# A change to a kernel

A Trainium2 kernel in raw Bass. Each change is traced through the code before it is run; then its result is given, and at the end why.

## The kernel

This version passes the check below.

~~~python
from contextlib import ExitStack
import concourse.bass as bass
from concourse import mybir
ALU = mybir.AluOpType
ACT = mybir.ActivationFunctionType
F32 = mybir.dt.float32
F32R = mybir.dt.float32r
I32 = mybir.dt.int32
P = 128
def cin_tower(nc, dense_ctx, ids, tables, W_top1, b_top1, W_top2, b_top2, W_top3,
              filter_0, filter_1, eye, fold_scale, out):
    B, D_CTX = dense_ctx.shape
    F = ids.shape[1]
    D = tables[0].shape[1]
    N = filter_0.shape[2]
    H1 = W_top1.shape[1]
    H2 = W_top2.shape[1]
    BT = B // P
    DC = 4
    C = DC * P
    CPB = D // DC
    CHUNKS = BT * CPB
    ROWS = F + 16
    KT = 4
    TILES = DC * CHUNKS
    HB = C // N
    DQ = (4, 3, 4, 3)
    DQ_LAST = (3, 3, 3, 3)
    A_CHUNK, D_CHUNK = DC * F // HB - sum(DQ), sum(DQ)
    A_MOST = F // HB - min(DQ)
    LAG = 3
    RD, RA = 3, 2
    PR = 4
    EARLY = 3 * F // 4
    EARLY_NEXT = 22
    GATHER_CHUNKS = 20
    assert (F, D, N, B % P, DC) == (32, 32, 128, 0, 4)
    xt = nc.dram_tensor("xt_scratch", (CHUNKS, ROWS, C), F32).ap()
    w0_mm = nc.dram_tensor("w0_second_index_twice", (F, 2 * F, N), F32).ap()
    w0_hh = nc.dram_tensor("w0_first_index_twice", (2 * F, F, N), F32).ap()
    CH = ROWS * C
    with ExitStack() as ctx:
        def sb(name, shape, dt=F32):
            return ctx.enter_context(nc.sbuf_tensor(name, shape, dt))
        def psum(name, shape):
            return ctx.enter_context(nc.psum_tensor(name, shape, F32))
        def sem(name):
            return ctx.enter_context(nc.semaphore(name))
        acc0 = psum("acc0", [P, C])
        prod = psum("prod", [P, C])
        xm_ps = psum("xm_ps", [P, C])
        yd = psum("yd", [P, RD, C])
        ya = psum("ya", [P, RA, C])
        identity = sb("identity", [P, P])
        halves = sb("halves", [P, 1])
        idx = sb("idx", [P, BT, F], I32)
        emb = sb("emb", [P, BT, F * D])
        emb_sorted = sb("emb_sorted", [P, CPB, F * DC])
        xt_stage = sb("xt_stage", [P, CPB, P])
        xb = sb("xb", [P, KT, C])
        xm = sb("xm", [P, C])
        x16 = sb("x16", [3 * F, 2, C])
        hi = sb("hi", [P, 2, C], F32R)
        lo = sb("lo", [P, 2, C], F32R)
        small = sb("small", [3 * F, C])
        small_split = sb("small_split", [3 * F, C], F32R)
        prev_hi = sb("prev_hi", [P, 3, C], F32R)
        prev_lo = sb("prev_lo", [P, 3, C], F32R)
        w1_hi = sb("w1_hi", [P, F, N], F32R)
        w1_lo = sb("w1_lo", [P, F, N], F32R)
        scaled = sb("scaled", [P, PR, A_MOST * C])
        scaled_flat = scaled[:].rearrange("p r c -> p (r c)")
        w1_raw = scaled_flat[:, 0:F * N].rearrange("p (h n) -> p h n", h=F)
        w0_a, w0_b = (scaled_flat[:, F * N + KT * N * r:F * N + KT * N * (r + 1)].rearrange("p (t n) -> p t n", t=KT)
                      for r in range(2))
        w16 = scaled_flat[0:3 * F, (F + 2 * KT) * N:(F + 2 * KT + 1) * N]
        quarter = sb("quarter", [P, 2, C])
        part = sb("part", [P, PR, 2, N])
        acc = sb("acc", [P, 2, 2, N])
        w0_hi = sb("w0_hi", [P, KT, N], F32R)
        w0_lo = sb("w0_lo", [P, KT, N], F32R)
        w16_split = sb("w16_split", [3 * F, N], F32R)
        sum0 = sb("sum0", [P, 2, C])
        half_sum = sb("half_sum", [P, 2 * P])
        pooled0 = sb("pooled0", [P, BT, P])
        pooled1_b = sb("pooled1_b", [P, BT, P])
        pooled1 = sb("pooled1", [P, BT, P])
        ctx_in = sb("ctx_in", [P, BT, D_CTX])
        ctx_t = sb("ctx_t", [D_CTX, B])
        ctx_share = sb("ctx_share", [P, H1 // P, B])
        wt1_sb = sb("wt1_sb", [P, 2, H1])
        wt1_ctx = sb("wt1_ctx", [D_CTX, H1])
        wt2_sb = sb("wt2_sb", [P, H1 // P, H2])
        wt3_sb = sb("wt3_sb", [P, H2 // P])
        bt1_sb = sb("bt1_sb", [P, H1 // P])
        bt2_sb = sb("bt2_sb", [P, H2 // P])
        tower_ps = [prod[:], xm_ps[:], ya[:, 0, :], ya[:, 1, :]]
        h1 = scaled[:, 0, 0:4 * C].rearrange("p (q c) -> p q c", q=4)
        h1_sum = scaled[:, 1, 0:4 * C].rearrange("p (q c) -> p q c", q=4)
        h2 = xb[:, 0:H2 // P, :]
        y = small[0:1, :]
        ids_loaded = sem("ids_loaded")
        later_ids_loaded = sem("later_ids_loaded")
        consts_loaded = sem("consts_loaded")
        w0_doubled = sem("w0_doubled")
        w0_loaded = sem("w0_loaded")
        w1_loaded = sem("w1_loaded")
        tower_loaded = sem("tower_loaded")
        w0_folded = sem("w0_folded")
        w_hi_ready = sem("w_hi_ready")
        w_lo_ready = sem("w_lo_ready")
        gathered_first = sem("gathered_first")
        gathered = [sem(f"gathered_{t}") for t in range(BT)]
        sorted_d = sem("sorted_d")
        xt_first_written = sem("xt_first_written")
        xt_written = sem("xt_written")
        xm_loaded = sem("xm_loaded")
        xb_loaded = [sem(f"xb_loaded_{r}") for r in range(2)]
        x16_loaded = sem("x16_loaded")
        xm_in_psum = sem("xm_in_psum")
        product_ready = sem("product_ready")
        hi_ready = sem("hi_ready")
        lo_ready = sem("lo_ready")
        split_used = sem("split_used")
        small_ready = sem("small_ready")
        small_hi_ready = sem("small_hi_ready")
        small_lo_ready = sem("small_lo_ready")
        l0_done = sem("l0_done")
        prev_hi_ready = sem("prev_hi_ready")
        prev_lo_ready = sem("prev_lo_ready")
        summed0 = sem("summed0")
        a_ready = sem("a_ready")
        a_used = sem("a_used")
        d_ready = sem("d_ready")
        halved = [sem(f"halved_{r}") for r in range(PR)]
        quartered = sem("quartered")
        last_added = sem("last_added")
        part_ready = sem("part_ready")
        chained = sem("chained")
        summed1 = sem("summed1")
        folded0 = sem("folded0")
        pooled1_turned = sem("pooled1_turned")
        pooled1_ready = sem("pooled1_ready")
        ctx_turned = sem("ctx_turned")
        ctx_ready = sem("ctx_ready")
        ctx_mm = sem("ctx_mm")
        ctx_share_ready = sem("ctx_share_ready")
        tower_sum = sem("tower_sum")
        tower_mm = sem("tower_mm")
        tower_relu = sem("tower_relu")
        y_ready = sem("y_ready")
        y_written = sem("y_written")
        TURN_LEAD = 3
        TURNS = ((1, 2), (2, 2))
        SORT_PARTS = 4
        def turning(c):
            return c + TURN_LEAD in [bt * CPB for bt in range(1, BT)]
        def turns_before(c):
            return 2 * (1 + sum(1 for bt in range(1, BT) if bt * CPB - TURN_LEAD < c))
        def dq(tile):
            return DQ_LAST[tile % DC] if tile >= TILES - DC else DQ[tile % DC]
        def aq(tile):
            return F // HB - dq(tile)
        def a_number(c, q, j):
            n = turns_before(c) + A_CHUNK * c + sum(aq(DC * c + t) for t in range(q)) + j
            if turning(c):
                n += sum(1 for at in TURNS if at <= (q, j))
            return n
        def turn_number(bt, half_of):
            return half_of if bt == 0 else a_number(bt * CPB - TURN_LEAD, *TURNS[half_of]) - 1
        D_BANKS = [(tile, j) for tile in range(TILES) for j in range(dq(tile))]
        def d_number(tile, j):
            return sum(dq(t) for t in range(tile)) + j
        def chain_base(tile):
            return HB * d_number(tile, 0) + tile + 2 * (tile == TILES)
        def quarters(tile):
            return tile + sum(aq(t) - 4 for t in range(tile))
        def scale_of(tile, h):
            c, q = tile // DC, tile % DC
            at = h * D + DC * (c % CPB) + q
            return emb[:, c // CPB, at:at + 1]
        def dram(tensor, offset, dims):
            return bass.AP(tensor.tensor, offset, dims)
        block = ctx.enter_context(nc.Block())
        @block.sync
        def _(sp):
            sp.dma_start(idx[:, 0, :], ids[0:P, :]).then_inc(ids_loaded, 16)
            sp.dma_start(identity[:], eye).then_inc(consts_loaded, 16)
            sp.dma_start(halves[:], fold_scale).then_inc(consts_loaded, 16)
            sp.dma_start(ctx_in[:], dense_ctx.rearrange("(t p) f -> p t f", p=P)).then_inc(consts_loaded, 16)
            sp.dma_start(idx[:, 1:BT, :], ids[P:B, :].rearrange("(t p) f -> p t f", p=P)).then_inc(later_ids_loaded, 16)
            for h in range(0, F, HB):
                sp.dma_start(w1_raw[:, h:h + HB, :], dram(filter_1, h * N * N, [[N, P], [N * N, HB], [1, N]])).then_inc(
                    w1_loaded, 16)
            def write_xt(bt, start, stop, done=xt_written):
                at = (bt * CPB + start) * CH
                piece = xt_stage[:, start:stop, :]
                sp.dma_start(dram(xt, at, [[P, P], [CH, stop - start], [1, P]]), piece).then_inc(done, 16)
                sp.dma_start(dram(xt, at + F * C, [[P, 64], [CH, stop - start], [1, P]]), piece[0:64]).then_inc(done, 16)
            def load_xm(c):
                if c > 0:
                    sp.wait_ge(xm_in_psum, c)
                sp.dma_start(xm[:], dram(xt, c * CH, [[C, F], [0, 4], [1, C]])).then_inc(xm_loaded, 16)
            def load_xb(c, r):
                if c > 0:
                    sp.wait_ge(product_ready, KT * (c - 1) + 2 * r + 2)
                sp.dma_start(xb[:, 2 * r:2 * r + 2, :], dram(xt, c * CH + 2 * C * r, [[C, F], [KT * C, 4], [1, 2 * C]])
                             ).then_inc(xb_loaded[r], 16)
            def load_x16(c):
                if c > 0:
                    sp.wait_ge(small_ready, c)
                for s in range(2):
                    sp.dma_start(x16[:, s, :], dram(xt, c * CH + 16 * C * s, [[0, 3], [C, F], [1, C]])).then_inc(
                        x16_loaded, 16)
            def load_l0(c):
                load_xm(c)
                load_xb(c, 0)
                load_x16(c)
                load_xb(c, 1)
            sp.wait_ge(a_used, 1)
            write_xt(0, 0, 2, xt_first_written)
            sp.wait_ge(xt_first_written, 32)
            load_l0(0)
            load_l0(1)
            sp.wait_ge(a_used, 2)
            write_xt(0, 2, 4)
            write_xt(0, 4, CPB)
            sp.wait_ge(xt_written, 64)
            for c in range(2, CHUNKS):
                bt = c // CPB
                if c % CPB == 0:
                    sp.wait_ge(a_used, turn_number(bt, 1) + 1)
                    write_xt(bt, 0, 4)
                    write_xt(bt, 4, CPB)
                    sp.wait_ge(xt_written, 64 * (bt + 1))
                load_l0(c)
            sp.wait_ge(y_ready, 1)
            sp.dma_start(out.rearrange("b o -> o b"), y).then_inc(y_written, 16)
            sp.wait_ge(y_written, 16)
        @block.gpsimd
        def _(pool):
            def gather(bt, f, done):
                pool.indirect_dma_start(
                    emb[:, bt, D * f:D * (f + 1)], None, tables[f],
                    bass.IndirectOffsetOnAxis(ap=idx[:, bt, f:f + 1], axis=0)).then_inc(done, 16)
            pool.wait_ge(ids_loaded, 16)
            for f in range(EARLY):
                gather(0, f, gathered_first)
            for f in range(EARLY, F):
                gather(0, f, gathered[0])
            pool.wait_ge(later_ids_loaded, 16)
            for f in range(EARLY_NEXT):
                gather(1, f, gathered[1])
            def halve(tile):
                pool.wait_ge(a_used, a_number(tile // DC, tile % DC, 3) + 1)
                piece = scaled[:, tile % PR, :]
                pool.dma_start(piece[:, 0:2 * C], piece[:, 2 * C:4 * C], accum_op=ALU.add).then_inc(halved[tile % PR], 16)
            def sum_up(tile):
                piece, four = scaled[:, tile % PR, :], quarter[:, tile % 2, :]
                if tile > 1:
                    pool.wait_ge(part_ready, tile - 1)
                pool.wait_ge(halved[tile % PR], 16 * (tile // PR + 1))
                pool.tensor_tensor(four, piece[:, 0:C], piece[:, C:2 * C], ALU.add).then_inc(quartered, 1)
                pool.wait_ge(quartered, quarters(tile) + 1)
                if aq(tile) == 5:
                    pool.wait_ge(a_used, a_number(tile // DC, tile % DC, 4) + 1)
                    pool.tensor_tensor(four, four, piece[:, 4 * C:5 * C], ALU.add).then_inc(quartered, 1)
                    pool.wait_ge(quartered, quarters(tile) + 2)
                if tile >= PR:
                    pool.wait_ge(chained, chain_base(tile - PR) + 2)
                pool.tensor_tensor(part[:, tile % PR].rearrange("p i n -> p (i n)"), four[:, 0:2 * N], four[:, 2 * N:4 * N],
                                   ALU.add).then_inc(part_ready, 1)
            def sum_last():
                tile = TILES - 1
                piece, four = scaled[:, tile % PR, :], quarter[:, tile % 2, :]
                pool.wait_ge(part_ready, tile - 1)
                for j in range(1, aq(tile)):
                    pool.wait_ge(a_used, a_number(tile // DC, tile % DC, j) + 1)
                    before = piece[:, 0:C] if j == 1 else four
                    if j > 1:
                        pool.wait_ge(last_added, j - 1)
                    pool.tensor_tensor(four, before, piece[:, C * j:C * (j + 1)], ALU.add).then_inc(last_added, 1)
                    if j == 2:
                        sum_up(tile - 1)
                pool.wait_ge(last_added, aq(tile) - 1)
                pool.tensor_tensor(part[:, tile % PR].rearrange("p i n -> p (i n)"), four[:, 0:2 * N], four[:, 2 * N:4 * N],
                                   ALU.add).then_inc(part_ready, 1)
            def fold0(bt):
                pool.wait_ge(summed0, CPB * (bt + 1))
                pool.tensor_tensor(half_sum[:], sum0[:, bt % 2, 0:2 * P], sum0[:, bt % 2, 2 * P:C], ALU.add).then_inc(folded0, 1)
                pool.wait_ge(folded0, 2 * bt + 1)
                pool.tensor_tensor(pooled0[:, bt, :], half_sum[:, 0:P], half_sum[:, P:2 * P], ALU.add).then_inc(folded0, 1)
            def small_product(c):
                pool.wait_ge(x16_loaded, 32 * (c + 1))
                pool.wait_ge(small_lo_ready, c)
                pool.tensor_tensor(small[:], x16[:, 0, :], x16[:, 1, :], ALU.mult).then_inc(small_ready, 1)
            def small_low(c):
                pool.wait_ge(small_hi_ready, c + 1)
                low_third = small_split[0:F]
                pool.tensor_tensor(low_third, small[0:F], low_third.bitcast(F32), ALU.subtract).then_inc(small_lo_ready, 1)
            later = [(bt, f) for bt in range(1, BT) for f in range(F)][EARLY_NEXT:]
            per_tile = [len(later) * k // (DC * GATHER_CHUNKS) for k in range(DC * GATHER_CHUNKS + 1)]
            small_product(1)
            for c in range(CHUNKS):
                if c + 1 < CHUNKS:
                    small_low(c + 1)
                for q in range(DC):
                    if DC * c + q == TILES - 1:
                        sum_last()
                        continue
                    halve(DC * c + q)
                    if c + q > 0:
                        sum_up(DC * c + q - 1)
                    if c < GATHER_CHUNKS:
                        for bt, f in later[per_tile[DC * c + q]:per_tile[DC * c + q + 1]]:
                            gather(bt, f, gathered[bt])
                    if q == 1 and GATHER_CHUNKS <= c < CHUNKS - 2:
                        small_product(c + 2)
                    if q == 1 and c % CPB == CPB - 1:
                        fold0(c // CPB)
        @block.scalar
        def _(act):
            for r in range(2):
                act.dma_start(dram(w0_mm, r * F * N, [[2 * F * N, F], [1, F * N]]),
                              dram(filter_0, 0, [[F * N, F], [1, F * N]])).then_inc(w0_doubled, 16)
                act.dma_start(dram(w0_hh, r * F * F * N, [[F * N, F], [1, F * N]]),
                              dram(filter_0, 0, [[F * N, F], [1, F * N]])).then_inc(w0_doubled, 16)
            act.wait_ge(w0_doubled, 64)
            act.dma_start(w0_a, dram(w0_mm, 0, [[(2 * F + 1) * N, F], [KT * N, 4], [1, KT * N]])).then_inc(
                w0_loaded, 16)
            for t in range(KT):
                act.dma_start(w0_b[:, t, :], dram(w0_hh, t * F * N, [[(F + 1) * N, F], [KT * F * N, 4], [1, N]])
                              ).then_inc(w0_loaded, 16)
            for r in range(3):
                act.dma_start(w16[F * r:F * (r + 1)], dram(w0_mm, 16 * N, [[(2 * F + 1) * N, F], [1, N]])).then_inc(
                    w0_loaded, 16)
            act.dma_start(wt1_sb[:], W_top1[0:2 * P, :].rearrange("(t p) n -> p t n", p=P)).then_inc(tower_loaded, 16)
            act.dma_start(wt1_ctx[:], W_top1[2 * N:2 * N + D_CTX, :]).then_inc(tower_loaded, 16)
            act.dma_start(wt2_sb[:], W_top2.rearrange("(t p) n -> p t n", p=P)).then_inc(tower_loaded, 16)
            with nc.allow_non_contiguous_dma(reason="a few hundred words, once"):
                act.dma_start(wt3_sb[:], W_top3.rearrange("(t p) n -> p (t n)", p=P)).then_inc(tower_loaded, 16)
                act.dma_start(bt1_sb[:], b_top1.rearrange("(t p) -> p t", p=P)).then_inc(tower_loaded, 16)
                act.dma_start(bt2_sb[:], b_top2.rearrange("(t p) -> p t", p=P)).then_inc(tower_loaded, 16)
            act.wait_ge(w0_loaded, 16 * (KT + 4))
            act.activation(w16_split[:], w16, ACT.Copy).then_inc(w_hi_ready, 1)
            act.wait_ge(w0_folded, 2)
            act.activation(w0_hi[:], w0_a, ACT.Copy).then_inc(w_hi_ready, 1)
            act.wait_ge(ctx_turned, 1)
            act.activation(ctx_t[:], acc0[0:D_CTX, :], ACT.Copy).then_inc(ctx_ready, 1)
            act.wait_ge(w1_loaded, 16 * (F // HB))
            for s in range(2):
                act.activation(w1_hi[:, s * F // 2:(s + 1) * F // 2, :], w1_raw[:, s * F // 2:(s + 1) * F // 2, :],
                               ACT.Copy).then_inc(w_hi_ready, 1)
            def copy_ctx_share(q):
                act.wait_ge(ctx_mm, q + 1)
                act.activation(ctx_share[:, q, :], yd[:, q % 2, :], ACT.Identity,
                               bias=bt1_sb[:, q:q + 1]).then_inc(ctx_share_ready, 1)
            act.wait_ge(tower_loaded, 16 * 6)
            for q in range(H1 // P):
                copy_ctx_share(q)
            def sort_d(bt, fields):
                act.activation(emb_sorted[:, :, DC * fields.start:DC * fields.stop].rearrange("b g (h d) -> b g h d", d=DC),
                               emb[:, bt, D * fields.start:D * fields.stop].rearrange("b (h g d) -> b g h d", g=CPB, d=DC),
                               ACT.Copy).then_inc(sorted_d, 1)
            def stage_xt(bt, half_of):
                n = turn_number(bt, half_of)
                act.wait_ge(a_ready, n + 1)
                if bt > 0 and half_of == 0:
                    act.wait_ge(xt_written, 64 * bt)
                act.activation(xt_stage[:, 4 * half_of:4 * half_of + 4, :], ya[:, n % RA, :], ACT.Copy).then_inc(a_used, 1)
            def copy_xm(c):
                act.wait_ge(xm_loaded, 16 * (c + 1))
                if c > 0:
                    act.wait_ge(product_ready, KT * c)
                act.activation(xm_ps[:], xm[:], ACT.Copy).then_inc(xm_in_psum, 1)
            def split_high(c, k):
                n = KT * c + k
                act.wait_ge(product_ready, n + 1)
                if n > 1:
                    act.wait_ge(split_used, n - 1)
                act.activation(hi[:, n % 2, :], prod[:], ACT.Copy).then_inc(hi_ready, 1)
            def small_high(c):
                act.wait_ge(small_ready, c + 1)
                if c > 0:
                    act.wait_ge(l0_done, c)
                act.activation(small_split[:], small[:], ACT.Copy).then_inc(small_hi_ready, 1)
            def prev_high(c):
                act.wait_ge(l0_done, c + 1)
                if c > 2:
                    act.wait_ge(d_ready, D_CHUNK * (c - 2))
                act.activation(prev_hi[:, c % 3, :], acc0[:], ACT.Relu).then_inc(prev_hi_ready, 1)
            def scale_bank(c, q, j):
                n, tile = a_number(c, q, j), DC * c + q
                act.wait_ge(a_ready, n + 1)
                if j == 0 and tile >= PR:
                    act.wait_ge(part_ready, tile - PR + 1)
                for i in range(HB):
                    op = act.activation(scaled[:, tile % PR, C * j + N * i:C * j + N * (i + 1)],
                                        ya[:, n % RA, N * i:N * (i + 1)], ACT.Copy,
                                        scale=scale_of(tile, HB * (dq(tile) + j) + i))
                op.then_inc(a_used, 1)
            act.wait_ge(gathered_first, 16 * EARLY)
            sort_d(0, slice(0, EARLY))
            act.wait_ge(gathered[0], 16 * (F - EARLY))
            sort_d(0, slice(EARLY, F))
            stage_xt(0, 0)
            stage_xt(0, 1)
            copy_xm(0)
            split_high(0, 0)
            small_high(0)
            for k in range(1, KT):
                split_high(0, k)
            prev_high(0)
            for c in range(CHUNKS):
                for q in range(DC):
                    for j in range(aq(DC * c + q)):
                        if turning(c) and (q, j) in TURNS:
                            stage_xt((c + TURN_LEAD) // CPB, TURNS.index((q, j)))
                        scale_bank(c, q, j)
                        if turning(c) and q == 0 and j < SORT_PARTS:
                            bt = (c + TURN_LEAD) // CPB
                            if j == 0:
                                act.wait_ge(gathered[bt], 16 * F)
                            sort_d(bt, slice(F * j // SORT_PARTS, F * (j + 1) // SORT_PARTS))
                        if (c, q) == (0, 0):
                            if j == 0:
                                copy_xm(1)
                            if j == 1:
                                split_high(1, 0)
                            if j == 2:
                                split_high(1, 1)
                            if j == 3:
                                small_high(1)
                        elif j == 0 and (q < 3 and c + 1 < CHUNKS):
                            split_high(c + 1, q + 1)
                        if j == 0 and (q == 3 and c + 2 < CHUNKS):
                            split_high(c + 2, 0)
                        if (q, j) == (3, 1) and c + 1 < CHUNKS:
                            prev_high(c + 1)
                        if c + 2 < CHUNKS:
                            if (q, j) == (2, 2):
                                copy_xm(c + 2)
                            if (q, j) == (3, 3):
                                small_high(c + 2)
            for s, bts in enumerate((slice(0, BT - 1), slice(BT - 1, BT))):
                act.wait_ge(pooled1_turned, s + 1)
                act.activation(pooled1[:, bts], acc0[:, P * bts.start:P * bts.stop].rearrange("p (t b) -> p t b", b=P),
                               ACT.Copy).then_inc(pooled1_ready, 1)
            for q in range(H1 // P):
                act.wait_ge(tower_sum, q + 1)
                act.activation(h1[:, q, :], h1_sum[:, q, :], ACT.Relu).then_inc(tower_relu, 1)
            act.wait_ge(tower_mm, H1 // P + H2 // P)
            for q in range(H2 // P):
                act.activation(h2[:, q, :], yd[:, q, :], ACT.Relu,
                               bias=bt2_sb[:, q:q + 1]).then_inc(tower_relu, 1)
            act.wait_ge(tower_mm, H1 // P + H2 // P + 1)
            act.activation(y, acc0[0:1, :], ACT.Copy).then_inc(y_ready, 1)
        @block.vector
        def _(dve):
            dve.wait_ge(consts_loaded, 48)
            dve.wait_ge(w0_loaded, 16 * (4 + KT))
            dve.tensor_tensor(w0_a, w0_a, w0_b, ALU.add).then_inc(w0_folded, 1)
            dve.wait_ge(w0_folded, 1)
            dve.tensor_scalar(w0_a[:, 0, :], w0_a[:, 0, :], halves[:, 0:1], None, ALU.mult).then_inc(w0_folded, 1)
            dve.wait_ge(w_hi_ready, 2)
            dve.tensor_tensor(w0_lo[:], w0_a, w0_hi[:].bitcast(F32), ALU.subtract).then_inc(w_lo_ready, 1)
            low_third = w16_split[2 * F:3 * F]
            dve.tensor_tensor(low_third, w16[2 * F:3 * F], low_third.bitcast(F32), ALU.subtract).then_inc(w_lo_ready, 1)
            for s in range(2):
                dve.wait_ge(w_hi_ready, 3 + s)
                fields = slice(s * F // 2, (s + 1) * F // 2)
                dve.tensor_tensor(w1_lo[:, fields, :], w1_raw[:, fields, :], w1_hi[:, fields, :].bitcast(F32),
                                  ALU.subtract).then_inc(w_lo_ready, 1)
            def product(c, k):
                n = KT * c + k
                if k == 0:
                    dve.wait_ge(xm_in_psum, c + 1)
                if k % 2 == 0:
                    dve.wait_ge(xb_loaded[k // 2], 16 * (c + 1))
                if n > 0:
                    dve.wait_ge(lo_ready, n)
                dve.tensor_tensor(prod[:], xb[:, k, :], xm_ps[:], ALU.mult).then_inc(product_ready, 1)
            def split_low(c, k):
                n = KT * c + k
                dve.wait_ge(hi_ready, n + 1)
                dve.tensor_tensor(lo[:, n % 2, :], prod[:], hi[:, n % 2, :].bitcast(F32), ALU.subtract).then_inc(lo_ready, 1)
            def prev_low(c):
                dve.wait_ge(prev_hi_ready, c + 1)
                dve.scalar_tensor_tensor(prev_lo[:, c % 3, :], acc0[:], 0.0, prev_hi[:, c % 3, :].bitcast(F32),
                                         ALU.max, ALU.subtract).then_inc(prev_lo_ready, 1)
            def add_to_sum0(c):
                bt = c // CPB
                total = sum0[:, bt % 2, :]
                if c % CPB == 0:
                    if bt > 1:
                        dve.wait_ge(folded0, 2 * bt - 2)
                    dve.tensor_scalar(total, acc0[:], 0.0, None, ALU.max).then_inc(summed0, 1)
                else:
                    dve.wait_ge(summed0, c)
                    dve.scalar_tensor_tensor(total, acc0[:], 0.0, total, ALU.max, ALU.add).then_inc(summed0, 1)
            def first_small():
                dve.wait_ge(x16_loaded, 32)
                dve.tensor_tensor(small[:], x16[:, 0, :], x16[:, 1, :], ALU.mult).then_inc(small_ready, 1)
                dve.wait_ge(small_hi_ready, 1)
                low_third = small_split[0:F]
                dve.tensor_tensor(low_third, small[0:F], low_third.bitcast(F32), ALU.subtract).then_inc(small_lo_ready, 1)
            def small_product(c):
                dve.wait_ge(x16_loaded, 32 * (c + 1))
                dve.wait_ge(small_lo_ready, c)
                dve.tensor_tensor(small[:], x16[:, 0, :], x16[:, 1, :], ALU.mult).then_inc(small_ready, 1)
            def add_bank(tile, j):
                n, base, last = d_number(tile, j), chain_base(tile), dq(tile) - 1
                dve.wait_ge(d_ready, n + 1)
                if j == 0:
                    if tile < TILES - 1:
                        dve.wait_ge(part_ready, tile + 1)
                    if tile > 1:
                        dve.wait_ge(chained, chain_base(tile - 1))
                for i in range(HB):
                    y_part, chain = yd[:, n % RD, N * i:N * (i + 1)], acc[:, tile % 2, i % 2, :]
                    before = part[:, tile % PR, i, :] if (j == 0 and i < 2) else chain
                    after = y_part if (j, i) == (last, HB - 1) else chain
                    if j > 0 or i > 1:
                        dve.wait_ge(chained, base + HB * j + i - 1)
                    if tile == TILES - 1 and j == 0 and i < 2:
                        dve.tensor_scalar(after, y_part, scale_of(tile, i), None, ALU.mult).then_inc(chained, 1)
                    else:
                        dve.scalar_tensor_tensor(after, y_part, scale_of(tile, HB * j + i), before,
                                                 ALU.mult, ALU.add).then_inc(chained, 1)
            def end_of_chains(tile):
                last = dq(tile) - 1
                return yd[:, d_number(tile, last) % RD, N * (HB - 1):N * HB]
            def join_chains(tile):
                total = end_of_chains(tile)
                base = chain_base(tile) + HB * dq(tile)
                dve.wait_ge(chained, base)
                dve.tensor_tensor(total, total, acc[:, tile % 2, 0, :], ALU.add).then_inc(chained, 1)
                if tile == TILES - 1:
                    dve.wait_ge(part_ready, TILES)
                    for i in range(2):
                        dve.wait_ge(chained, base + 1 + i)
                        dve.tensor_tensor(total, total, part[:, tile % PR, i, :], ALU.add).then_inc(chained, 1)
            def add_to_sum1(tile):
                bt = tile // (DC * CPB)
                dve.wait_ge(chained, chain_base(tile + 1))
                if tile % (DC * CPB) == 0:
                    dve.tensor_scalar(pooled1_b[:, bt, :], end_of_chains(tile), 0.0, None, ALU.max).then_inc(summed1, 1)
                else:
                    dve.wait_ge(summed1, tile)
                    dve.scalar_tensor_tensor(pooled1_b[:, bt, :], end_of_chains(tile), 0.0, pooled1_b[:, bt, :],
                                             ALU.max, ALU.add).then_inc(summed1, 1)
            product(0, 0)
            first_small()
            for k in range(KT):
                split_low(0, k)
                if k + 1 < KT:
                    product(0, k + 1)
            prev_low(0)
            add_to_sum0(0)
            product(1, 0)
            split_low(1, 0)
            product(1, 1)
            for c in range(CHUNKS + 1):
                for q in range(DC):
                    tile = DC * c + q - LAG
                    if tile >= TILES:
                        break
                    for j in range(dq(tile)):
                        if tile >= 0:
                            add_bank(tile, j)
                            if j == dq(tile) - 1:
                                join_chains(tile)
                        if j == 0 and (q < 3 and c + 1 < CHUNKS):
                            split_low(c + 1, q + 1)
                        if j == 0 and (q == 3 and c + 2 < CHUNKS):
                            split_low(c + 2, 0)
                        if j == 2 and (q < 2 and c + 1 < CHUNKS):
                            product(c + 1, q + 2)
                        if j == 2 and (q >= 2 and c + 2 < CHUNKS):
                            product(c + 2, q - 2)
                        if (q, j) == (2, 1) and c < GATHER_CHUNKS:
                            small_product(c + 2)
                        if (q, j) == (3, 1) and c + 1 < CHUNKS:
                            prev_low(c + 1)
                            add_to_sum0(c + 1)
                        if tile >= 0 and j == dq(tile) - 1:
                            add_to_sum1(tile)
            dve.wait_ge(ctx_share_ready, H1 // P)
            for q in range(H1 // P):
                dve.wait_ge(tower_mm, q + 1)
                dve.tensor_tensor(h1_sum[:, q, :], tower_ps[q], ctx_share[:, q, :], ALU.add).then_inc(tower_sum, 1)
        @block.tensor
        def _(pe):
            pe.wait_ge(consts_loaded, 48)
            for t in range(BT):
                turn = pe.transpose(acc0[0:D_CTX, P * t:P * (t + 1)], ctx_in[:, t, :], identity[:])
            turn.then_inc(ctx_turned, 1)
            pe.wait_ge(ctx_ready, 1)
            pe.wait_ge(tower_loaded, 16 * 6)
            for q in range(H1 // P):
                if q > 1:
                    pe.wait_ge(ctx_share_ready, q - 1)
                pe.matmul(yd[:, q % 2, :], wt1_ctx[:, P * q:P * (q + 1)], ctx_t[:], start=True,
                          stop=True).then_inc(ctx_mm, 1)
            def three_passes(dst, v_hi, v_lo, m_hi, m_lo, start, stop):
                pe.matmul(dst, v_hi, m_hi, start=start, stop=False)
                pe.matmul(dst, v_hi, m_lo, start=False, stop=False)
                return pe.matmul(dst, v_lo, m_hi, start=False, stop=stop)
            def turn_x(bt, half_of):
                n = turn_number(bt, half_of)
                if n >= RA:
                    pe.wait_ge(a_used, n - RA + 1)
                for q in range(4):
                    turn = pe.transpose(ya[:, n % RA, P * q:P * (q + 1)], emb_sorted[:, 4 * half_of + q, :], identity[:])
                turn.then_inc(a_ready, 1)
            def layer0(c, k):
                n = KT * c + k
                if k == 0 and c > 0:
                    pe.wait_ge(prev_hi_ready, c)
                    pe.wait_ge(summed0, c)
                pe.wait_ge(lo_ready, n + 1)
                three_passes(acc0[:], w0_hi[:, k, :], w0_lo[:, k, :], hi[:, n % 2, :], lo[:, n % 2, :],
                             k == 0, False).then_inc(split_used, 1)
            def layer0_rest(c):
                pe.wait_ge(small_lo_ready, c + 1)
                pe.matmul(acc0[:], w16_split[:], small_split[:], start=False, stop=True).then_inc(l0_done, 1)
            def bank(dst, c, q, fields):
                cols = slice(P * q, P * (q + 1))
                return three_passes(dst, prev_hi[:, c % 3, cols], prev_lo[:, c % 3, cols], w1_hi[:, fields, :],
                                    w1_lo[:, fields, :], True, True)
            def tower_pooled0(q):
                pe.matmul(tower_ps[q], wt1_sb[:, 0, P * q:P * (q + 1)], pooled0[:], start=True, stop=False)
            def bank_a(c, q, j):
                n, first = a_number(c, q, j), HB * (dq(DC * c + q) + j)
                pe.wait_ge(a_used, n - RA + 1)
                bank(ya[:, n % RA, :], c, q, slice(first, first + HB)).then_inc(a_ready, 1)
            def bank_d(tile, j):
                n = d_number(tile, j)
                if n >= RD:
                    before, k = D_BANKS[n - RD]
                    if k == dq(before) - 1:
                        pe.wait_ge(summed1, before + 1)
                    else:
                        pe.wait_ge(chained, chain_base(before) + HB * (k + 1))
                bank(yd[:, n % RD, :], tile // DC, tile % DC, slice(HB * j, HB * (j + 1))).then_inc(d_ready, 1)
            pe.wait_ge(sorted_d, 2)
            turn_x(0, 0)
            turn_x(0, 1)
            pe.wait_ge(w_lo_ready, 2)
            for k in range(KT):
                layer0(0, k)
            layer0_rest(0)
            pe.wait_ge(w_lo_ready, 4)
            pe.wait_ge(ctx_share_ready, H1 // P)
            for c in range(CHUNKS + 1):
                if c < CHUNKS:
                    pe.wait_ge(prev_hi_ready, c + 1)
                    pe.wait_ge(prev_lo_ready, c + 1)
                for q in range(DC):
                    tile = DC * c + q - LAG
                    if tile >= TILES:
                        break
                    for j in range(max(aq(DC * c + q), dq(tile))):
                        if turning(c) and (q, j) in TURNS:
                            bt = (c + TURN_LEAD) // CPB
                            pe.wait_ge(sorted_d, 2 + SORT_PARTS * bt)
                            turn_x(bt, TURNS.index((q, j)))
                        if c < CHUNKS and j < aq(DC * c + q):
                            bank_a(c, q, j)
                        if tile >= 0 and j < dq(tile):
                            bank_d(tile, j)
                    if (c, q) == (0, 0):
                        layer0(1, 0)
                    if q < 3 and c + 1 < CHUNKS:
                        layer0(c + 1, q + 1)
                        if q == 2:
                            layer0_rest(c + 1)
                    if q == 3 and c + 2 < CHUNKS:
                        layer0(c + 2, 0)
                    if DC * c + q == TILES - 1:
                        pe.wait_ge(folded0, 2 * BT)
                        tower_pooled0(0)
                        tower_pooled0(1)
                    if DC * c + q == TILES:
                        pe.wait_ge(a_used, a_number(CHUNKS - 1, DC - 1, aq(TILES - 1) - 1) + 1)
                        tower_pooled0(2)
                        pe.wait_ge(summed1, DC * CPB * (BT - 1))
                        for t in range(BT - 1):
                            turn = pe.transpose(acc0[:, P * t:P * (t + 1)], pooled1_b[:, t, :], identity[:])
                        turn.then_inc(pooled1_turned, 1)
                    if DC * c + q == TILES + 1:
                        tower_pooled0(3)
            def tower_pooled1(bts):
                for q in range(H1 // P):
                    mm = pe.matmul(tower_ps[q][:, P * bts.start:P * bts.stop], wt1_sb[:, 1, P * q:P * (q + 1)], pooled1[:, bts],
                                   start=False, stop=bts.stop == BT)
                    if bts.stop == BT:
                        mm.then_inc(tower_mm, 1)
            pe.wait_ge(pooled1_ready, 1)
            tower_pooled1(slice(0, BT - 1))
            pe.wait_ge(summed1, TILES)
            pe.transpose(acc0[:, P * (BT - 1):], pooled1_b[:, BT - 1, :], identity[:]).then_inc(pooled1_turned, 1)
            pe.wait_ge(pooled1_ready, 2)
            tower_pooled1(slice(BT - 1, BT))
            for t in range(H1 // P):
                pe.wait_ge(tower_relu, t + 1)
                for q in range(H2 // P):
                    mm = pe.matmul(yd[:, q, :], wt2_sb[:, t, P * q:P * (q + 1)], h1[:, t, :],
                                   start=t == 0, stop=t == H1 // P - 1)
                    if t == H1 // P - 1:
                        mm.then_inc(tower_mm, 1)
            for t in range(H2 // P):
                pe.wait_ge(tower_relu, H1 // P + t + 1)
                mm = pe.matmul(acc0[0:1, :], wt3_sb[:, t:t + 1], h2[:, t, :], start=t == 0, stop=t == H2 // P - 1)
            mm.then_inc(tower_mm, 1)
def kernel(**inputs):
    import numpy as np
    import concourse.bacc as bacc
    from concourse.bass_utils import run_bass_kernel_spmd
    nc = bacc.Bacc("TRN2", target_bir_lowering=False, num_devices=1)
    arrays = {}
    def given(name, a):
        arrays[f"in_{name}"] = np.ascontiguousarray(a)
        a = arrays[f"in_{name}"]
        return nc.dram_tensor(f"in_{name}", a.shape, mybir.dt.from_np(a.dtype), kind="ExternalInput").ap()
    n_fields = inputs["ids"].shape[1]
    scale = np.ones((P, 1), np.float32)
    scale[::4] = 0.5
    args = [given("dense_ctx", inputs["dense_ctx"]), given("ids", inputs["ids"]),
            [given(f"tbl_{f}", inputs[f"tbl_{f}"]) for f in range(n_fields)]]
    args += [given(n, inputs[n]) for n in ("W_top1", "b_top1", "W_top2", "b_top2", "W_top3",
                                           "L0_rec_filter_0", "L0_rec_filter_1")]
    args += [given("eye", np.eye(P, dtype=np.float32)), given("fold_scale", scale)]
    y = nc.dram_tensor("y", (inputs["ids"].shape[0], 1), F32, kind="ExternalOutput").ap()
    cin_tower(nc, *args, y)
    r = run_bass_kernel_spmd(nc, [arrays], core_ids=[0])
    return r.results[0]["y"]
~~~

## The check

Each version is built for the chip and then run in the instruction-level simulator with its race detector on. The run must end, and the outputs must be finite and agree with the reference within bounds. A version can fail by a data race, a semaphore race, a deadlock, NaN or inf, wrong values, a read of memory that it has not written, or a refusal by the build. The simulator fills memory that was never written with NaN and refuses most reads of bytes that still belong to an earlier tile. The race detector takes semaphore waits and drains, with what follows from them, as order. Queue order serves between TensorE's matmuls and transposes, except in the row-tile case below; on another engine it does not order a compute instruction's write after an earlier compute instruction's read, whatever the distance. It also counts as data races, when nothing orders them, two engines on one PSUM bank and 32-partition quadrant, reads included; two matmuls from different row tiles of one tiling mode into one bank and quadrant; and two Pool instructions in which different Q7 cores both read or both write the same 16 partitions, the cores being counted from each operand's start partition. A wait on an engine's compute instruction covers its earlier compute instructions. Most reads of SBUF or PSUM bytes last written under another tensor's name are refused, padding included.

## Change 1, to the kernel above

~~~diff
--- before.py
+++ after.py
@@ -87,7 +87,6 @@
         pooled1 = sb("pooled1", [P, BT, P])
         ctx_in = sb("ctx_in", [P, BT, D_CTX])
         ctx_t = sb("ctx_t", [D_CTX, B])
-        ctx_share = sb("ctx_share", [P, H1 // P, B])
         wt1_sb = sb("wt1_sb", [P, 2, H1])
         wt1_ctx = sb("wt1_ctx", [D_CTX, H1])
         wt2_sb = sb("wt2_sb", [P, H1 // P, H2])
@@ -96,9 +95,9 @@
         bt2_sb = sb("bt2_sb", [P, H2 // P])
         tower_ps = [prod[:], xm_ps[:], ya[:, 0, :], ya[:, 1, :]]
         h1 = scaled[:, 0, 0:4 * C].rearrange("p (q c) -> p q c", q=4)
-        h1_sum = scaled[:, 1, 0:4 * C].rearrange("p (q c) -> p q c", q=4)
         h2 = xb[:, 0:H2 // P, :]
         y = small[0:1, :]
+        EARLY_B, LAST_B = slice(0, B - P), slice(B - P, B)
         ids_loaded = sem("ids_loaded")
         later_ids_loaded = sem("later_ids_loaded")
         consts_loaded = sem("consts_loaded")
@@ -143,11 +142,11 @@
         pooled1_ready = sem("pooled1_ready")
         ctx_turned = sem("ctx_turned")
         ctx_ready = sem("ctx_ready")
-        ctx_mm = sem("ctx_mm")
-        ctx_share_ready = sem("ctx_share_ready")
-        tower_sum = sem("tower_sum")
-        tower_mm = sem("tower_mm")
-        tower_relu = sem("tower_relu")
+        l1_mm = sem("l1_mm")
+        l2_mm = sem("l2_mm")
+        l3_mm = sem("l3_mm")
+        h1_ready = sem("h1_ready")
+        h2_ready = sem("h2_ready")
         y_ready = sem("y_ready")
         y_written = sem("y_written")
         TURN_LEAD = 3
@@ -171,6 +170,7 @@
         D_BANKS = [(tile, j) for tile in range(TILES) for j in range(dq(tile))]
         def d_number(tile, j):
             return sum(dq(t) for t in range(tile)) + j
+        last_banks = [yd[:, d_number(TILES - 1, j) % RD, :] for j in range(RD)]
         def chain_base(tile):
             return HB * d_number(tile, 0) + tile + 2 * (tile == TILES)
         def quarters(tile):
@@ -234,7 +234,7 @@
                     write_xt(bt, 4, CPB)
                     sp.wait_ge(xt_written, 64 * (bt + 1))
                 load_l0(c)
-            sp.wait_ge(y_ready, 1)
+            sp.wait_ge(y_ready, 2)
             sp.dma_start(out.rearrange("b o -> o b"), y).then_inc(y_written, 16)
             sp.wait_ge(y_written, 16)
         @block.gpsimd
@@ -351,13 +351,7 @@
             for s in range(2):
                 act.activation(w1_hi[:, s * F // 2:(s + 1) * F // 2, :], w1_raw[:, s * F // 2:(s + 1) * F // 2, :],
                                ACT.Copy).then_inc(w_hi_ready, 1)
-            def copy_ctx_share(q):
-                act.wait_ge(ctx_mm, q + 1)
-                act.activation(ctx_share[:, q, :], yd[:, q % 2, :], ACT.Identity,
-                               bias=bt1_sb[:, q:q + 1]).then_inc(ctx_share_ready, 1)
             act.wait_ge(tower_loaded, 16 * 6)
-            for q in range(H1 // P):
-                copy_ctx_share(q)
             def sort_d(bt, fields):
                 act.activation(emb_sorted[:, :, DC * fields.start:DC * fields.stop].rearrange("b g (h d) -> b g h d", d=DC),
                                emb[:, bt, D * fields.start:D * fields.stop].rearrange("b (h g d) -> b g h d", g=CPB, d=DC),
@@ -442,19 +436,33 @@
                                 copy_xm(c + 2)
                             if (q, j) == (3, 3):
                                 small_high(c + 2)
-            for s, bts in enumerate((slice(0, BT - 1), slice(BT - 1, BT))):
-                act.wait_ge(pooled1_turned, s + 1)
-                act.activation(pooled1[:, bts], acc0[:, P * bts.start:P * bts.stop].rearrange("p (t b) -> p t b", b=P),
-                               ACT.Copy).then_inc(pooled1_ready, 1)
-            for q in range(H1 // P):
-                act.wait_ge(tower_sum, q + 1)
-                act.activation(h1[:, q, :], h1_sum[:, q, :], ACT.Relu).then_inc(tower_relu, 1)
-            act.wait_ge(tower_mm, H1 // P + H2 // P)
-            for q in range(H2 // P):
-                act.activation(h2[:, q, :], yd[:, q, :], ACT.Relu,
-                               bias=bt2_sb[:, q:q + 1]).then_inc(tower_relu, 1)
-            act.wait_ge(tower_mm, H1 // P + H2 // P + 1)
-            act.activation(y, acc0[0:1, :], ACT.Copy).then_inc(y_ready, 1)
+            def copy_pooled1(n, bts):
+                act.wait_ge(pooled1_turned, n + 1)
+                turned = acc0[:, 0:B - P] if n == 0 else last_banks[1][:, 0:P]
+                act.activation(pooled1[:, bts], turned.rearrange("p (t b) -> p t b", b=P), ACT.Copy).then_inc(pooled1_ready, 1)
+            def relu_h1(n, rows):
+                for q in range(H1 // P):
+                    act.wait_ge(l1_mm, n * H1 // P + q + 1)
+                    act.activation(h1[:, q, rows], tower_ps[q][:, rows], ACT.Relu,
+                                   bias=bt1_sb[:, q:q + 1]).then_inc(h1_ready, 1)
+            def relu_h2(m, n, rows, bank):
+                act.wait_ge(l2_mm, n * H2 // P + m + 1)
+                act.activation(h2[:, m, rows], bank[:, 0:rows.stop - rows.start], ACT.Relu,
+                               bias=bt2_sb[:, m:m + 1]).then_inc(h2_ready, 1)
+            def copy_y(n, rows, bank):
+                act.wait_ge(l3_mm, n + 1)
+                act.activation(y[:, rows], bank[0:1, 0:rows.stop - rows.start], ACT.Copy).then_inc(y_ready, 1)
+            copy_pooled1(0, slice(0, BT - 1))
+            act.wait_ge(part_ready, TILES - DC + 1)
+            relu_h1(0, EARLY_B)
+            relu_h2(0, 0, EARLY_B, acc0[:])
+            copy_pooled1(1, slice(BT - 1, BT))
+            relu_h1(1, LAST_B)
+            relu_h2(1, 0, EARLY_B, last_banks[0])
+            relu_h2(0, 1, LAST_B, last_banks[2])
+            relu_h2(1, 1, LAST_B, acc0[:])
+            copy_y(0, EARLY_B, last_banks[0])
+            copy_y(1, LAST_B, prod[:])
         @block.vector
         def _(dve):
             dve.wait_ge(consts_loaded, 48)
@@ -585,10 +593,6 @@
                             add_to_sum0(c + 1)
                         if tile >= 0 and j == dq(tile) - 1:
                             add_to_sum1(tile)
-            dve.wait_ge(ctx_share_ready, H1 // P)
-            for q in range(H1 // P):
-                dve.wait_ge(tower_mm, q + 1)
-                dve.tensor_tensor(h1_sum[:, q, :], tower_ps[q], ctx_share[:, q, :], ALU.add).then_inc(tower_sum, 1)
         @block.tensor
         def _(pe):
             pe.wait_ge(consts_loaded, 48)
@@ -596,12 +600,6 @@
                 turn = pe.transpose(acc0[0:D_CTX, P * t:P * (t + 1)], ctx_in[:, t, :], identity[:])
             turn.then_inc(ctx_turned, 1)
             pe.wait_ge(ctx_ready, 1)
-            pe.wait_ge(tower_loaded, 16 * 6)
-            for q in range(H1 // P):
-                if q > 1:
-                    pe.wait_ge(ctx_share_ready, q - 1)
-                pe.matmul(yd[:, q % 2, :], wt1_ctx[:, P * q:P * (q + 1)], ctx_t[:], start=True,
-                          stop=True).then_inc(ctx_mm, 1)
             def three_passes(dst, v_hi, v_lo, m_hi, m_lo, start, stop):
                 pe.matmul(dst, v_hi, m_hi, start=start, stop=False)
                 pe.matmul(dst, v_hi, m_lo, start=False, stop=False)
@@ -628,8 +626,14 @@
                 cols = slice(P * q, P * (q + 1))
                 return three_passes(dst, prev_hi[:, c % 3, cols], prev_lo[:, c % 3, cols], w1_hi[:, fields, :],
                                     w1_lo[:, fields, :], True, True)
-            def tower_pooled0(q):
-                pe.matmul(tower_ps[q], wt1_sb[:, 0, P * q:P * (q + 1)], pooled0[:], start=True, stop=False)
+            def tower_ctx(q, rows):
+                pe.matmul(tower_ps[q][:, rows], wt1_ctx[:, P * q:P * (q + 1)], ctx_t[:, rows], start=True, stop=False)
+            def tower_pooled0(q, rows):
+                pe.matmul(tower_ps[q][:, rows], wt1_sb[:, 0, P * q:P * (q + 1)],
+                          pooled0[:, rows.start // P:rows.stop // P], start=False, stop=False)
+            def tower_pooled1(q, rows, bts):
+                pe.matmul(tower_ps[q][:, rows], wt1_sb[:, 1, P * q:P * (q + 1)], pooled1[:, bts],
+                          start=False, stop=True).then_inc(l1_mm, 1)
             def bank_a(c, q, j):
                 n, first = a_number(c, q, j), HB * (dq(DC * c + q) + j)
                 pe.wait_ge(a_used, n - RA + 1)
@@ -651,7 +655,7 @@
                 layer0(0, k)
             layer0_rest(0)
             pe.wait_ge(w_lo_ready, 4)
-            pe.wait_ge(ctx_share_ready, H1 // P)
+            pe.wait_ge(tower_loaded, 16 * 6)
             for c in range(CHUNKS + 1):
                 if c < CHUNKS:
                     pe.wait_ge(prev_hi_ready, c + 1)
@@ -677,42 +681,54 @@
                             layer0_rest(c + 1)
                     if q == 3 and c + 2 < CHUNKS:
                         layer0(c + 2, 0)
+                    if DC * c + q == TILES - 2:
+                        tower_ctx(0, EARLY_B)
+                        tower_ctx(1, EARLY_B)
                     if DC * c + q == TILES - 1:
-                        pe.wait_ge(folded0, 2 * BT)
-                        tower_pooled0(0)
-                        tower_pooled0(1)
+                        pe.wait_ge(folded0, 2 * (BT - 1))
+                        tower_pooled0(0, EARLY_B)
+                        tower_pooled0(1, EARLY_B)
                     if DC * c + q == TILES:
                         pe.wait_ge(a_used, a_number(CHUNKS - 1, DC - 1, aq(TILES - 1) - 1) + 1)
-                        tower_pooled0(2)
                         pe.wait_ge(summed1, DC * CPB * (BT - 1))
                         for t in range(BT - 1):
                             turn = pe.transpose(acc0[:, P * t:P * (t + 1)], pooled1_b[:, t, :], identity[:])
                         turn.then_inc(pooled1_turned, 1)
+                        tower_ctx(2, EARLY_B)
+                        tower_pooled0(2, EARLY_B)
                     if DC * c + q == TILES + 1:
-                        tower_pooled0(3)
-            def tower_pooled1(bts):
-                for q in range(H1 // P):
-                    mm = pe.matmul(tower_ps[q][:, P * bts.start:P * bts.stop], wt1_sb[:, 1, P * q:P * (q + 1)], pooled1[:, bts],
-                                   start=False, stop=bts.stop == BT)
-                    if bts.stop == BT:
-                        mm.then_inc(tower_mm, 1)
-            pe.wait_ge(pooled1_ready, 1)
-            tower_pooled1(slice(0, BT - 1))
+                        tower_ctx(3, EARLY_B)
+                        tower_pooled0(3, EARLY_B)
+                        pe.wait_ge(pooled1_ready, 1)
+                        for q1 in range(H1 // P):
+                            tower_pooled1(q1, EARLY_B, slice(0, BT - 1))
+            def layer2(m, n, rows, bank):
+                for t in range(H1 // P):
+                    pe.wait_ge(h1_ready, n * H1 // P + t + 1)
+                    mm = pe.matmul(bank[:, 0:rows.stop - rows.start], wt2_sb[:, t, P * m:P * (m + 1)], h1[:, t, rows],
+                                   start=t == 0, stop=t == H1 // P - 1)
+                mm.then_inc(l2_mm, 1)
+            def layer3(n, rows, bank):
+                pe.wait_ge(h2_ready, (n + 1) * H2 // P)
+                for m in range(H2 // P):
+                    mm = pe.matmul(bank[0:1, 0:rows.stop - rows.start], wt3_sb[:, m:m + 1], h2[:, m, rows],
+                                   start=m == 0, stop=m == H2 // P - 1)
+                mm.then_inc(l3_mm, 1)
+            layer2(0, 0, EARLY_B, acc0[:])
+            pe.wait_ge(folded0, 2 * BT)
+            for q in range(H1 // P):
+                tower_ctx(q, LAST_B)
+                tower_pooled0(q, LAST_B)
             pe.wait_ge(summed1, TILES)
-            pe.transpose(acc0[:, P * (BT - 1):], pooled1_b[:, BT - 1, :], identity[:]).then_inc(pooled1_turned, 1)
+            pe.transpose(last_banks[1][:, 0:P], pooled1_b[:, BT - 1, :], identity[:]).then_inc(pooled1_turned, 1)
             pe.wait_ge(pooled1_ready, 2)
-            tower_pooled1(slice(BT - 1, BT))
-            for t in range(H1 // P):
-                pe.wait_ge(tower_relu, t + 1)
-                for q in range(H2 // P):
-                    mm = pe.matmul(yd[:, q, :], wt2_sb[:, t, P * q:P * (q + 1)], h1[:, t, :],
-                                   start=t == 0, stop=t == H1 // P - 1)
-                    if t == H1 // P - 1:
-                        mm.then_inc(tower_mm, 1)
-            for t in range(H2 // P):
-                pe.wait_ge(tower_relu, H1 // P + t + 1)
-                mm = pe.matmul(acc0[0:1, :], wt3_sb[:, t:t + 1], h2[:, t, :], start=t == 0, stop=t == H2 // P - 1)
-            mm.then_inc(tower_mm, 1)
+            for q in range(H1 // P):
+                tower_pooled1(q, LAST_B, slice(BT - 1, BT))
+            layer2(1, 0, EARLY_B, last_banks[0])
+            layer2(0, 1, LAST_B, last_banks[2])
+            layer2(1, 1, LAST_B, acc0[:])
+            layer3(0, EARLY_B, last_banks[0])
+            layer3(1, LAST_B, prod[:])
 def kernel(**inputs):
     import numpy as np
     import concourse.bacc as bacc
~~~

### Trace

1. The diff in order:
- `ctx_share` (SBUF) and `h1_sum` (alias of scaled slot 1) go; `EARLY_B`, `LAST_B` come.
- Semaphores `ctx_mm`, `ctx_share_ready`, `tower_*` are replaced by `l1_mm`, `l2_mm`, `l3_mm`, `h1_ready`, `h2_ready`.
- `last_banks` names three `yd` banks.
- sp waits `y_ready` 2.
- ACT loses `copy_ctx_share` and gets a new tail in two batch pieces.
- DVE loses its `h1_sum` tail.
- PE loses the early context matmuls, gains `tower_ctx` in the tower banks, waits `tower_loaded` before the loop, waits `folded0` 6 at slot TILES-1, and gets a new tail.

2. Sizes. `ctx_t` [D_CTX, B] is filled from `acc0[0:D_CTX, :]`, so B=512 and BT=4. CPB=8, CHUNKS=32, TILES=128, HB=4, H1//P=4, H2//P=2. EARLY_B is 0:384, LAST_B is 384:512. `d_number(127, 0)` = 31*14+9 = 443, so `last_banks` are yd[2], yd[0], yd[1]. `end_of_chains(127)` lies in yd[1]. The eight PSUM banks are acc0, prod, xm_ps, yd 0-2 and ya 0-1.

3. Removed early block. Did it order anything else? PE still waits `ctx_ready` 1 before acc0 is rewritten by `layer0(0, 0)`, and `w_lo_ready` 4 before any bank whose result ACT scales over `w1_raw`. ACT still waits `tower_loaded` 96 before using the biases. The yd banks now have no ACT reader there, so no wait is owed. PE waits `tower_loaded` 96 before `wt1_ctx` and `wt1_sb`, and `ctx_ready` covers `ctx_t`.

4. Slot 126: `tower_ctx(0, EARLY_B)` writes prod, and q=1 writes xm_ps. Can DVE or ACT still use them? The last `product(31, 3)` is at DVE c=30, q=1, and `split_low(31, 3)` at q=2. PE waited `lo_ready` 128 for `layer0(31, 3)` at c=30, q=2. That follows `hi_ready` 128, hence ACT's read, and all products. The last `copy_xm` is c=31, earlier still. Closed by `pe.wait_ge(lo_ready, n + 1)`.

5. Slot 127: `folded0` 6 covers bt 0..2, and `pooled0[:, 0:3]` gives 384 columns. The old wait of 8 also implied `summed0` 32, that is, `add_to_sum0(31)` had finished reading acc0. Slot 128 transposes into acc0; is that read still ordered? DVE issues it at c=30, q=3, j=1, within tile 120. PE's `bank_d(124)` at slot 127, n=434, waits `chained` for bank 431, which is tile 123, and slot 128 waits for tile 124's. Those increments come from later DVE instructions, and the check lets such a wait cover earlier ones. `prev_high(31)` and `prev_low(31)` are covered by the 32-waits at c=31. The lost wait is replaced.

6. Tower bank groups. Slot 128 waits `a_used` for the last A bank before ya[0]; ya[1] follows at slot 129. Each EARLY group runs ctx start=True, pooled0, pooled1 stop=True, with nothing else written to its bank. The LAST ctx start=True clears the whole bank's written bits (PSUM page of the Trainium skill), but clears no data, and by then the EARLY sums are complete. They are also read: `layer2(0, 0, ...)` waits `h1_ready` 1..4 before any LAST matmul. Columns 384:512 are overwritten first, then accumulated. No open group is cut.

7. K differs between `tower_ctx` (D_CTX rows) and the 128-row matmuls into one bank. Do row tiles collide? Both operands start at partition 0, and a possibly smaller tile is another tiling mode than the full array. The check's collision names different row tiles of one mode. It does not apply, though this is the least settled operand choice since D_CTX is not printed.

8. Is h1 in scaled slot 0 free? Last tile with tile%4=0 is 124. ACT waits `part_ready` 125. Pool adds one per tile in order, and `sum_up(124)` at slot 125 makes 125, after `halved[0]` and after its five-piece read. Tiles 125-127 use slots 1-3. Closed by `act.wait_ge(part_ready, TILES - DC + 1)`.

9. Semaphore values. PE `l2_mm` order is (m,n) = (0,0),(1,0),(0,1),(1,1): 1,2,3,4. ACT waits `n*2+m+1`: 1,2,3,4. `l1_mm` is 4 then 8; `relu_h1(1)` waits 5..8. `h2_ready` is 1..4; `layer3` waits 2 and 4. `l3_mm` is 1,2 and `y_ready` 2. Each semaphore has one incrementing engine.

10. Tail banks:
- `layer2(0,0)` in acc0 follows `pooled1_ready` 1, so ACT's acc0 read is over.
- The last transpose into yd[0] and layer2 into yd[2], yd[1] follow `summed1` 128, the last DVE use of yd.
- `layer2(1,1)` reuses acc0 after `relu_h2(0,0)`, which precedes `copy_pooled1(1)` on ACT, and PE waited `pooled1_ready` 2.
- `layer3(0)` rewrites yd[2] after `h2_ready` 2, that is, after its reader `relu_h2(1,0)`.
- `layer3(1)` rewrites prod after `h1_ready` 5.
While ACT reads yd[2] in `relu_h2(1,0)`, PE writes yd[1] or acc0; while it reads yd[1], PE writes acc0. No shared bank appears.

11. SBUF tail. h2 in xb: ACT waited `product_ready` 128 before, so all xb reads are done. `relu_h1(1)` writes columns 384:512 while `layer2(1,0)` reads 0:384, disjoint. `y` in small: small's last readers, `small_high(31)` and `small_low(31)`, precede `l0_done` 32, which ACT waited for. `pooled0[:, 3:4]` follows `folded0` 8. All h1, h2, pooled1 and y columns are written before being read.

12. Deadlock question. PE at slot 129 waits `pooled1_ready` 1 before issuing `bank_d(127)`. ACT needs only its finished A banks and `pooled1_turned` 1. Those A banks need `part_ready` 124, and Pool needs `chained` for tile 119. None needs tile 127 on DVE. PE then issues `bank_d(127)` before `layer2(0,0)`, whose `h1_ready` needs `part_ready` 125, which Pool reaches at slot 125. `copy_pooled1(1)` comes after `relu_h2(0,0)`, whose matmul PE issues before the transpose. No cycle.

13. Arithmetic. h1 = relu(ctx + pooled0 + pooled1 + b1), h2 = relu(W2·h1 + b2), with the right slices `wt2_sb[:, t, P*m:...]` and `wt3_sb[:, m:m+1]`; y halves land at their rows. Operands are fp32, each output fits one bank, and SBUF use shrinks.

14. Weighing: no fault is found. The riskiest access is the slot-128 transposes into acc0 without the old `folded0` 8, closed by `bank_d`'s `chained` waits on tiles past 120. A pass is forecast, with small doubt over the mixed-K accumulation.

Verdict before the run: it passes the check (chance of passing: 88 in 100).

### Result

The version passed the check. It also gave the right result on a Trainium2 chip.

## Why change 1 passed

A near version failed with a data race:

~~~text
PsumBankConflict: PSUM bank conflict (core 0): Activation READ(yd) and the earlier PE WRITE(yd) both use PSUM bank 5, partitions 0-31, and nothing orders them: the earlier instruction is PE instruction #3569 and engine Activation is only synchronized with PE instructions through #3560.
Prior Instruction I-16260 :  PE Matmult wait:S[h2_ready]>=1 out=[dt.float32@yd_set+1024:[[1536, 1], [1, 384]]] in=[dt.float32@xb_set:[[2048, 128], [1, 384]], dt.float32@wt3_sb_set:[[2, 128], [1, 1]]] start_tensor_calc=True stop_tensor_calc=False tile_size=(128, 32) tile_position=(0, 0) 
[cut]
~~~

From that version to this one:

~~~diff
--- before.py
+++ after.py
@@ -686,5 +686,5 @@
                         tower_ctx(1, EARLY_B)
                     if DC * c + q == TILES - 1:
-                        pe.wait_ge(folded0, 2 * BT)
+                        pe.wait_ge(folded0, 2 * (BT - 1))
                         tower_pooled0(0, EARLY_B)
                         tower_pooled0(1, EARLY_B)
@@ -710,10 +710,11 @@
                 mm.then_inc(l2_mm, 1)
             def layer3(n, rows, bank):
+                pe.wait_ge(h2_ready, (n + 1) * H2 // P)
                 for m in range(H2 // P):
-                    pe.wait_ge(h2_ready, n * H2 // P + m + 1)
                     mm = pe.matmul(bank[0:1, 0:rows.stop - rows.start], wt3_sb[:, m:m + 1], h2[:, m, rows],
                                    start=m == 0, stop=m == H2 // P - 1)
                 mm.then_inc(l3_mm, 1)
             layer2(0, 0, EARLY_B, acc0[:])
+            pe.wait_ge(folded0, 2 * BT)
             for q in range(H1 // P):
                 tower_ctx(q, LAST_B)
~~~

The easiest place to break is `layer3(0, EARLY_B, last_banks[0])`, which overwrites a bank that ACT has just been reading. `last_banks[0]` is yd[2], since `d_number(127, 0)` is 443. ACT reads it in `relu_h2(1, 0, EARLY_B, last_banks[0])`, its second `h2_ready` increment; the first comes from `relu_h2(0, 0, EARLY_B, acc0[:])`. `pe.wait_ge(h2_ready, (n + 1) * H2 // P)` stands before the loop over m and asks for 2 when n is 0, so the read is over before the first output matmul.

The near version waited `n * H2 // P + m + 1` inside the loop, which is 1 at n=0, m=0. That covers only the data dependence on h2 row 0. Its message shows the matmul with `S[h2_ready]>=1` writing `yd_set+1024` in a [1, 384] shape: element 1024 is yd[2], the reported bank 5, partitions 0-31. The printed part does not name the unordered ACT read, but the code leaves one candidate. `relu_h2(1, 0, ...)` is the only ACT read of yd[2] in the tail besides `copy_y(0, ...)`, which waits for `l3_mm`. The instruction numbers agree: the closing matmul of `layer2(1, 0, ...)`, for which `relu_h2(1, 0, ...)` waits, is followed by four matmuls of `layer2(0, 1, ...)`, four of `layer2(1, 1, ...)` and then the first of `layer3(0, ...)`, nine in all, as from #3560 to #3569.

The deciding rule is in the check's text and the message: two engines on one PSUM bank and quadrant need an order. The Trainium skill's PSUM page gives the same hazard for the chip. The two `folded0` edits only delay the full count until the LAST_B matmuls need it.

The trace in hindsight. The forecast was right. Step 10 decided it: "layer3(0) rewrites yd[2] after `h2_ready` 2" is the order that the near version lacked. Step 14 ranked the acc0 transposes as riskiest, while the near version broke at yd[2]; its `chained` argument recounts correctly (bank 431 is tile 123, `add_to_sum0(31)` sits at tile 120).
False in step 10: "while it reads yd[1], PE writes acc0". After `h2_ready` 2 and `layer2(1, 1, ...)`, PE may also be in `layer3(0)`, writing yd[2]. The banks still differ, so the conclusion stands.
Step 7 rested on an unprinted `D_CTX` and a reading of tiling modes; the pass settles that no conflict is raised in the check, and the chip run gave the right result.

To carry over. When a matmul reuses a PSUM bank that another engine has been reading, count the semaphore value of that last read separately from the value its inputs need, and see that the waits before the first matmul cover both.
